# Ordering between the Pool engine's scan products and the next-group weight transposes around the last group of the attention stage

A Trainium2 kernel in raw Bass, reviewed for correctness before it was run.

## The reference

~~~python
import numpy as np
import jax
import jax.numpy as jnp
def _softmax(x, axis=-1):
    return jax.nn.softmax(x, axis=axis)
def _gelu(x):
    return jax.nn.gelu(x, approximate=True)
def _silu(x):
    return jax.nn.silu(x)
def _sigmoid(x):
    return jax.nn.sigmoid(x)
def _layernorm(x, axis=-1, eps=1e-05):
    m = jnp.mean(x, axis=axis, keepdims=True)
    v = jnp.var(x, axis=axis, keepdims=True)
    return (x - m) / jnp.sqrt(v + eps)
def _scatter_add(tgt, idx, src, axis=0):
    return tgt.at[idx].add(src)
def _segment_sum(src, seg, n):
    return jax.ops.segment_sum(src, seg, n)
kernel_name = 'mk_adaln_attn_ffn_d1_seqx_r8_b8c92d'
def setup_inputs(seed: int=0):
    np.random.seed(seed)
    _w = jnp.asarray
    def _rec_inputs():
        import jax
        import jax.numpy as jnp
        _rk = jax.random.key(seed)
        x = -0.000125 + 0.9999 * jax.random.normal(jax.random.fold_in(_rk, 1), (128, 32, 512), jnp.float32)
        _lenS = 32 - jax.random.randint(jax.random.fold_in(_rk, 7), (128,), 0, max(1, 32 // 4) + 1, jnp.int32)
        _lenS2 = 32 - jax.random.randint(jax.random.fold_in(_rk, 8), (128,), 0, max(1, 32 // 4) + 1, jnp.int32)
        cond_128 = 0.0061147 + 1.02565 * jax.random.normal(jax.random.fold_in(_rk, 11), (128, 128), jnp.float32)
        fside_S_0 = -0.022604 + 0.987366 * jax.random.normal(jax.random.fold_in(_rk, 12), (32,), jnp.float32)
        return (x, cond_128, fside_S_0)
    x, cond_128, fside_S_0 = _rec_inputs()
    def _L0_cond_setup():
        import jax, jax.numpy as jnp
        import numpy as np
        K = 8
        T = 1.0
        D_EMBD = 128
        IN_C = 32
        OUT_C = 32
        BS = 32
        H = 512
        HID = 128
        key = jax.random.key(seed)
        ks = jax.random.split(key, 10)
        s = lambda fan_in: 1.0 / np.sqrt(fan_in)
        return {'x': jax.random.normal(ks[0], (BS, IN_C, H), dtype=jnp.float32), 'embedding': jax.random.normal(ks[1], (BS, D_EMBD), dtype=jnp.float32), 'W0': jax.random.normal(ks[2], (D_EMBD, HID), dtype=jnp.float32) * s(D_EMBD), 'b0': jnp.zeros((HID,), dtype=jnp.float32), 'W1': jax.random.normal(ks[3], (HID, HID), dtype=jnp.float32) * s(HID), 'b1': jnp.zeros((HID,), dtype=jnp.float32), 'W2': jax.random.normal(ks[4], (HID, K), dtype=jnp.float32) * s(HID), 'b2': jnp.zeros((K,), dtype=jnp.float32), 'weight': jax.random.normal(ks[5], (K, OUT_C, IN_C, 1), dtype=jnp.float32) * s(IN_C), 'bias_k': jax.random.normal(ks[6], (K, OUT_C), dtype=jnp.float32) * 0.1}
    _L0_cond_all = _L0_cond_setup()
    _L0_cond_in = {k: v for k, v in _L0_cond_all.items() if k in ('W0', 'b0', 'W1', 'b1', 'W2', 'b2', 'weight', 'bias_k')}
    del _L0_cond_all
    def _L0_attn_setup():
        import jax, jax.numpy as jnp
        import numpy as np
        from jax import lax
        H = 64
        P = 64
        N = 128
        G = 8
        K = 4
        D_MODEL = 512
        I = H * P
        GN = G * N
        CONV_DIM = I + 2 * GN
        PROJ = I + CONV_DIM + H
        EPS = 1e-05
        GROUP_SIZE = I // G
        def _reference_tuple_inner(hidden_states, in_proj_w, conv_weight, conv_bias, dt_bias, A_log, D, norm_weight, out_proj_w):
            B, L, _ = hidden_states.shape
            proj = jnp.einsum('bld,pd->blp', hidden_states, in_proj_w)
            gate = proj[..., :I]
            hbc = proj[..., I:I + CONV_DIM]
            dt = proj[..., -H:]
            pad = jnp.pad(hbc, ((0, 0), (K - 1, 0), (0, 0)))
            conv = conv_bias
            for k in range(K):
                conv = conv + pad[:, k:k + L, :] * conv_weight[:, k]
            xBC = jax.nn.silu(conv)
            x = xBC[..., :I].reshape(B, L, H, P)
            Bm = xBC[..., I:I + GN].reshape(B, L, G, N)
            Cm = xBC[..., I + GN:].reshape(B, L, G, N)
            hpg = H // G
            B_h = jnp.repeat(Bm, hpg, axis=2)
            C_h = jnp.repeat(Cm, hpg, axis=2)
            dt_p = jax.nn.softplus(dt + dt_bias)
            A = -jnp.exp(A_log)
            dA = jnp.exp(dt_p * A)
            dtx = dt_p[..., None] * x
            def step(state, inp):
                dA_t, dtx_t, B_t, C_t = inp
                state = state * dA_t[..., None, None] + dtx_t[..., None] * B_t[:, :, None, :]
                y_t = jnp.einsum('bhpn,bhn->bhp', state, C_t)
                return (state, y_t)
            xs = (jnp.moveaxis(dA, 1, 0), jnp.moveaxis(dtx, 1, 0), jnp.moveaxis(B_h, 1, 0), jnp.moveaxis(C_h, 1, 0))
            state0 = jnp.zeros((B, H, P, N), jnp.float32)
            final_state, ys = lax.scan(step, state0, xs)
            y = jnp.moveaxis(ys, 0, 1) + x * D[None, None, :, None]
            y = y.reshape(B, L, I)
            yg = y.reshape(B, L, G, GROUP_SIZE)
            var = jnp.mean(yg * yg, axis=-1, keepdims=True)
            yn = (yg * lax.rsqrt(var + EPS)).reshape(B, L, I) * norm_weight
            yn = yn * jax.nn.silu(gate)
            out = jnp.einsum('bli,di->bld', yn, out_proj_w)
            conv_state_new = jnp.moveaxis(hbc[:, L - (K - 1):, :], 1, 2)
            return (out, conv_state_new, final_state)
        key = jax.random.key(seed)
        ks = jax.random.split(key, 6)
        B, L = (2, 256)
        s = 0.02
        return {'hidden_states': jax.random.normal(ks[0], (B, L, D_MODEL), jnp.float32), 'in_proj_w': jax.random.normal(ks[1], (PROJ, D_MODEL), jnp.float32) * s, 'conv_weight': jax.random.normal(ks[2], (CONV_DIM, K), jnp.float32) * s, 'conv_bias': jnp.zeros((CONV_DIM,), jnp.float32), 'dt_bias': jnp.ones((H,), jnp.float32), 'A_log': jnp.log(jnp.arange(1, H + 1, dtype=jnp.float32)), 'D': jnp.ones((H,), jnp.float32), 'norm_weight': jnp.ones((I,), jnp.float32), 'out_proj_w': jax.random.normal(ks[3], (D_MODEL, I), jnp.float32) * s}
    _L0_attn_all = _L0_attn_setup()
    _L0_attn_in = {k: v for k, v in _L0_attn_all.items() if k in ('in_proj_w', 'conv_weight', 'conv_bias', 'dt_bias', 'A_log', 'D', 'norm_weight', 'out_proj_w')}
    del _L0_attn_all
    def _L0_cond2_setup():
        import jax, jax.numpy as jnp
        import numpy as np
        from jax import lax
        N, C_IN, L = (32, 32, 512)
        C_OUT, K, GROUPS = (32, 9, 4)
        C_DIM, PAD, STRIDE = (128, 4, 1)
        key = jax.random.key(seed)
        k1, k2, k3, k4, k5 = jax.random.split(key, 5)
        x = jax.random.normal(k1, (N, C_IN, L), dtype=jnp.float32)
        c = jax.random.normal(k2, (N, C_DIM), dtype=jnp.float32)
        weight = jax.random.normal(k3, (C_OUT, C_IN // GROUPS, K), dtype=jnp.float32)
        c_weight = jax.random.normal(k4, (C_OUT, C_DIM), dtype=jnp.float32)
        bias = jax.random.normal(k5, (C_OUT,), dtype=jnp.float32)
        return {'x': x, 'c': c, 'weight': weight, 'c_weight': c_weight, 'bias': bias}
    _L0_cond2_all = _L0_cond2_setup()
    _L0_cond2_in = {k: v for k, v in _L0_cond2_all.items() if k in ('weight', 'c_weight')}
    del _L0_cond2_all
    def _L0_ffn_setup():
        import jax, jax.numpy as jnp
        import numpy as np
        B_L, B_H = (4, 8)
        LIN_SLOPE, LIN_INTER, EST_T = (1.0, 0.0, 64.0)
        BATCH, SEQ, IN_F, OUT_F = (4, 256, 512, 512)
        MAX_BITS = 8
        def dequant_kbit(qweight, lut, bit):
            O, I32 = (qweight.shape[1], qweight.shape[2])
            shifts = jnp.arange(32, dtype=jnp.int32)
            idx = jnp.zeros((O, I32 * 32), dtype=jnp.int32)
            for p in range(bit):
                bits = (qweight[p][:, :, None] >> shifts & 1).reshape(O, I32 * 32)
                idx = idx | bits << p
            return jnp.take_along_axis(lut, idx, axis=1)
        key = jax.random.key(seed)
        k = jax.random.split(key, 5)
        x = jax.random.normal(k[0], (BATCH, SEQ, IN_F), dtype=jnp.float32)
        qweight = jax.random.randint(k[1], (MAX_BITS, OUT_F, IN_F // 32), 0, 2147483647, dtype=jnp.int32)
        lut4 = jax.random.normal(k[2], (OUT_F, 2 ** B_L), dtype=jnp.float32) * 0.02
        lut8 = jax.random.normal(k[3], (OUT_F, 2 ** B_H), dtype=jnp.float32) * 0.02
        bias = jax.random.normal(k[4], (OUT_F,), dtype=jnp.float32) * 0.01
        return {'x': x, 'qweight': qweight, 'lut4': lut4, 'lut8': lut8, 'bias': bias}
    _L0_ffn_all = _L0_ffn_setup()
    _L0_ffn_in = {k: v for k, v in _L0_ffn_all.items() if k in ('qweight', 'lut4', 'lut8', 'bias')}
    del _L0_ffn_all
    return {'x': x, 'cond_128': cond_128, 'fside_S_0': fside_S_0, 'L0_cond_W0': _L0_cond_in['W0'], 'L0_cond_b0': _L0_cond_in['b0'], 'L0_cond_W1': _L0_cond_in['W1'], 'L0_cond_b1': _L0_cond_in['b1'], 'L0_cond_W2': _L0_cond_in['W2'], 'L0_cond_b2': _L0_cond_in['b2'], 'L0_cond_weight': _L0_cond_in['weight'], 'L0_cond_bias_k': _L0_cond_in['bias_k'], 'L0_attn_in_proj_w': _L0_attn_in['in_proj_w'], 'L0_attn_conv_weight': _L0_attn_in['conv_weight'], 'L0_attn_conv_bias': _L0_attn_in['conv_bias'], 'L0_attn_dt_bias': _L0_attn_in['dt_bias'], 'L0_attn_A_log': _L0_attn_in['A_log'], 'L0_attn_D': _L0_attn_in['D'], 'L0_attn_norm_weight': _L0_attn_in['norm_weight'], 'L0_attn_out_proj_w': _L0_attn_in['out_proj_w'], 'L0_cond2_weight': _L0_cond2_in['weight'], 'L0_cond2_c_weight': _L0_cond2_in['c_weight'], 'L0_ffn_qweight': _L0_ffn_in['qweight'], 'L0_ffn_lut4': _L0_ffn_in['lut4'], 'L0_ffn_lut8': _L0_ffn_in['lut8'], 'L0_ffn_bias': _L0_ffn_in['bias']}
def reference(x, cond_128, fside_S_0, L0_cond_W0, L0_cond_b0, L0_cond_W1, L0_cond_b1, L0_cond_W2, L0_cond_b2, L0_cond_weight, L0_cond_bias_k, L0_attn_in_proj_w, L0_attn_conv_weight, L0_attn_conv_bias, L0_attn_dt_bias, L0_attn_A_log, L0_attn_D, L0_attn_norm_weight, L0_attn_out_proj_w, L0_cond2_weight, L0_cond2_c_weight, L0_ffn_qweight, L0_ffn_lut4, L0_ffn_lut8, L0_ffn_bias):
    import jax
    import jax.numpy as jnp
    def _L0_cond_ref(x, embedding, W0, b0, W1, b1, W2, b2, weight, bias_k):
        import jax, jax.numpy as jnp
        import numpy as np
        K = 8
        T = 1.0
        D_EMBD = 128
        IN_C = 32
        OUT_C = 32
        BS = 32
        H = 512
        HID = 128
        h = jax.nn.gelu(embedding @ W0 + b0, approximate=False)
        h = jax.nn.gelu(h @ W1 + b1, approximate=False)
        att = jax.nn.softmax((h @ W2 + b2) / T, axis=-1)
        agg_w = jnp.einsum('bk,koi->boi', att, weight[..., 0])
        agg_b = att @ bias_k
        out = jnp.einsum('boi,bih->boh', agg_w, x) + agg_b[:, :, None]
        return out
    def _L0_attn_ref(hidden_states, in_proj_w, conv_weight, conv_bias, dt_bias, A_log, D, norm_weight, out_proj_w):
        import jax, jax.numpy as jnp
        import numpy as np
        from jax import lax
        H = 64
        P = 64
        N = 128
        G = 8
        K = 4
        D_MODEL = 512
        I = H * P
        GN = G * N
        CONV_DIM = I + 2 * GN
        PROJ = I + CONV_DIM + H
        EPS = 1e-05
        GROUP_SIZE = I // G
        def _reference_tuple_inner(hidden_states, in_proj_w, conv_weight, conv_bias, dt_bias, A_log, D, norm_weight, out_proj_w):
            B, L, _ = hidden_states.shape
            proj = jnp.einsum('bld,pd->blp', hidden_states, in_proj_w)
            gate = proj[..., :I]
            hbc = proj[..., I:I + CONV_DIM]
            dt = proj[..., -H:]
            pad = jnp.pad(hbc, ((0, 0), (K - 1, 0), (0, 0)))
            conv = conv_bias
            for k in range(K):
                conv = conv + pad[:, k:k + L, :] * conv_weight[:, k]
            xBC = jax.nn.silu(conv)
            x = xBC[..., :I].reshape(B, L, H, P)
            Bm = xBC[..., I:I + GN].reshape(B, L, G, N)
            Cm = xBC[..., I + GN:].reshape(B, L, G, N)
            hpg = H // G
            B_h = jnp.repeat(Bm, hpg, axis=2)
            C_h = jnp.repeat(Cm, hpg, axis=2)
            dt_p = jax.nn.softplus(dt + dt_bias)
            A = -jnp.exp(A_log)
            dA = jnp.exp(dt_p * A)
            dtx = dt_p[..., None] * x
            def step(state, inp):
                dA_t, dtx_t, B_t, C_t = inp
                state = state * dA_t[..., None, None] + dtx_t[..., None] * B_t[:, :, None, :]
                y_t = jnp.einsum('bhpn,bhn->bhp', state, C_t)
                return (state, y_t)
            xs = (jnp.moveaxis(dA, 1, 0), jnp.moveaxis(dtx, 1, 0), jnp.moveaxis(B_h, 1, 0), jnp.moveaxis(C_h, 1, 0))
            state0 = jnp.zeros((B, H, P, N), jnp.float32)
            final_state, ys = lax.scan(step, state0, xs)
            y = jnp.moveaxis(ys, 0, 1) + x * D[None, None, :, None]
            y = y.reshape(B, L, I)
            yg = y.reshape(B, L, G, GROUP_SIZE)
            var = jnp.mean(yg * yg, axis=-1, keepdims=True)
            yn = (yg * lax.rsqrt(var + EPS)).reshape(B, L, I) * norm_weight
            yn = yn * jax.nn.silu(gate)
            out = jnp.einsum('bli,di->bld', yn, out_proj_w)
            conv_state_new = jnp.moveaxis(hbc[:, L - (K - 1):, :], 1, 2)
            return (out, conv_state_new, final_state)
        return _reference_tuple_inner(hidden_states, in_proj_w, conv_weight, conv_bias, dt_bias, A_log, D, norm_weight, out_proj_w)[0]
    def _L0_cond2_ref(x, c, weight, c_weight, bias):
        import jax, jax.numpy as jnp
        import numpy as np
        from jax import lax
        N, C_IN, L = (32, 32, 512)
        C_OUT, K, GROUPS = (32, 9, 4)
        C_DIM, PAD, STRIDE = (128, 4, 1)
        out = lax.conv_general_dilated(x, weight, window_strides=(STRIDE,), padding=[(PAD, PAD)], dimension_numbers=('NCH', 'OIH', 'NCH'), feature_group_count=GROUPS)
        ctx = jnp.einsum('nd,od->no', c, c_weight)
        out = out + ctx[:, :, None] + bias[None, :, None]
        return out
    def _L0_ffn_ref(x, qweight, lut4, lut8, bias):
        import jax, jax.numpy as jnp
        import numpy as np
        B_L, B_H = (4, 8)
        LIN_SLOPE, LIN_INTER, EST_T = (1.0, 0.0, 64.0)
        BATCH, SEQ, IN_F, OUT_F = (4, 256, 512, 512)
        MAX_BITS = 8
        def dequant_kbit(qweight, lut, bit):
            O, I32 = (qweight.shape[1], qweight.shape[2])
            shifts = jnp.arange(32, dtype=jnp.int32)
            idx = jnp.zeros((O, I32 * 32), dtype=jnp.int32)
            for p in range(bit):
                bits = (qweight[p][:, :, None] >> shifts & 1).reshape(O, I32 * 32)
                idx = idx | bits << p
            return jnp.take_along_axis(lut, idx, axis=1)
        e = jnp.linalg.norm(x, axis=-1) * LIN_SLOPE + LIN_INTER
        mask = e > EST_T
        w_l = dequant_kbit(qweight, lut4, B_L)
        w_h = dequant_kbit(qweight, lut8, B_H)
        y_l = jnp.einsum('bsi,oi->bso', x, w_l)
        y_h = jnp.einsum('bsi,oi->bso', x, w_h)
        y = jnp.where(mask[..., None], y_h, y_l) + bias
        return y
    x = x + _L0_attn_ref(_L0_cond_ref(x, cond_128, L0_cond_W0, L0_cond_b0, L0_cond_W1, L0_cond_b1, L0_cond_W2, L0_cond_b2, L0_cond_weight, L0_cond_bias_k), L0_attn_in_proj_w, L0_attn_conv_weight, L0_attn_conv_bias, L0_attn_dt_bias, L0_attn_A_log, L0_attn_D, L0_attn_norm_weight, L0_attn_out_proj_w)
    x = x + _L0_ffn_ref(_L0_cond2_ref(x, cond_128, L0_cond2_weight, L0_cond2_c_weight, fside_S_0), L0_ffn_qweight, L0_ffn_lut4, L0_ffn_lut8, L0_ffn_bias)
    return x
_drawn_inputs = setup_inputs
def setup_inputs(seed=0):
    import zlib
    import numpy as np
    out = dict(_drawn_inputs(seed))
    spreads = {'L0_cond_b0': (0.0, 0.8),
     'L0_cond_b1': (0.0, 0.8),
     'L0_cond_b2': (0.0, 2.0),
     'L0_attn_conv_bias': (0.0, 0.1),
     'L0_attn_dt_bias': (1.0, 0.6),
     'L0_attn_D': (1.0, 0.6),
     'L0_attn_norm_weight': (1.0, 0.6)}
    factors = {'L0_cond_W0': 4.013,
     'L0_cond_W1': 3.731,
     'L0_cond_W2': 3.563,
     'L0_cond_bias_k': 8.0,
     'L0_attn_conv_weight': 8.0,
     'L0_attn_A_log': 64.0,
     'L0_ffn_bias': 63.846}
    for name, (base, spread) in spreads.items():
        noise = np.random.default_rng([zlib.crc32(name.encode()), seed]).standard_normal(out[name].shape)
        drawn = base * np.exp(spread * noise) if base else spread * noise
        out[name] = jnp.asarray(drawn.astype(out[name].dtype))
    for name, factor in factors.items():
        out[name] = (out[name] * factor).astype(out[name].dtype)
    return out
~~~

## The kernel before

This version failed with a data race:

~~~text
RaceCondition: Single-core race (core 0)
WRITE(segr_83) without proper synchronization with prior op READ(halves0_92) that updates s2_next_turned0 to 896, but this WRITE only waited on s2_next_turned0 >= 880. The prior op is SDMA packets on HWDGE queue of SP (qSPDynamicHW) engines 0,1,2,3,4,5,6,7,8,9,10,11,12,13,14,15 (#939 on engine 0).
Prior Instruction I-1340 :  SP DmaTransposeAnt out=[dt.uint16@turned_halves0_94_set:[[1024, 128], [128, 8], [1, 128]]] in=[dt.uint16@halves0_92_set:[[1024, 128], [1, 1024]]] tile_src_rows=16 tile_src_cols=128  update:S[s2_next_turned0]+=16
Current Instruction I-1905 :  PL TensorTensor wait:S[s2_seg]>=R[Pool_tmp_1902] out=[dt.float32r@segr_83_set:[[2048, 128], [1, 1024]]] in=[dt.float32@adts_76_set:[[64, 128], [1, 32], [0, 32]], dt.float32@mask_le_set:[[32, 128], [0, 32], [1, 32]]] op=AluOpType.mult  update:S[s2_segr]++1
~~~

Parts that the change does not touch are left out, as marked.

~~~python
from contextlib import ExitStack
import concourse.bass as bass
from concourse import mybir
F32 = mybir.dt.float32
F32R = mybir.dt.float32r
I32 = mybir.dt.int32
U8 = mybir.dt.uint8
U16 = mybir.dt.uint16
ALU = mybir.AluOpType
ACT = mybir.ActivationFunctionType
AX = mybir.AxisListType
ds = bass.ds
P = 128
NB, L, DM = 128, 32, 512
TOK = NB * L
BLK = 512
NBLK = TOK // BLK
TT = BLK // P
BT = P // L
KC = DM // P
H, HP, NS, G = 64, 64, 128, 8
INNER = H * HP
GN = G * NS
CONV = INNER + 2 * GN
HG = H // G
GI = INNER // G
CT = GI // P
TAPS = 4
EPS = 1e-5
NEXP = 8
NCODE = 256
OT = DM // P
NIT = G * NBLK
NW4, NW8 = 15, 17
NLOW = 16
KW = 9
R = 4
NQ = (KW - 1 + R - 1) // R + 1
MW = P + NQ - 1
CG = 8
NSQ = 2
NCBQ = KW * R
MASK_T2 = 64.0 * 64.0 * (1.0 + 2.0 ** -23)
DECAY_FLOOR = -200.0
LOGA_CAP = 85.0
PASSES = ((0, 0), (0, 1), (1, 0))
NCV = 2 + CT
NPJ_ALL = NCV + CT
NWC = NCV + CT + KC
SEGB = TT * HG * L // 512
NSTAGE = 4
PREP = 8
NLD, NLD2 = 10, 4
TOP = 163808
LINE = 512
NEARLY = 9
RAW_AT = TOP - 4 * (TOK + 2 * TT * DM)
WT_BYTES = 4 * NPJ_ALL * 2 * DM
HT_BYTES = 4 * 2 * KC * BLK
# ... lines 60 to 62 left out
CTX_AT = X2_AT + 4 * TT * DM
BIAS_AT = CTX_AT + 4 * TOK
PROJ_BANK = (0, 1, 2, 0, 1, 2, 0, 1, 4, 7)
# ... lines 66 to 95 left out
def mix_part(nc, a, sh, ctx):
    def sem(name):
        return ctx.enter_context(nc.semaphore(name))
# ... lines 99 to 148 left out
    TURN = (3, 6, 7, 4, 6, 7, 4, 5, 4, 5, 6, 4, 3, 7)
    TURN_AFTER = (0, 0, 0, 0, 2, 3, 4, 0, 7, 8, 0, 0, 0, 0)
# ... lines 151 to 561 left out
    def vector_part(dve):
        bit_words = bits[:, :, :, :].rearrange("p n t i -> p (n t i)").bitcast(I32)
        WORDS = OT * DM // 4
# ... lines 565 to 726 left out
def attend_part(nc, a, sh, ctx):
    def sem(name):
        return ctx.enter_context(nc.semaphore(name))
# ... lines 730 to 770 left out
    SEG, CB, OUT, SSQ = (4, 5), 3, (4, 5, 6, 7), 3
    scanned = sh.low_banks
    s_raw = [sem(f"s2_raw{u}") for u in range(2)]
    s_nsplit = sem("s2_next_split")
    s_nturn = [sem(f"s2_next_turned{u}") for u in range(2)]
    s_ngo = sem("s2_next_turn_may_start")
    s_nready = sem("s2_next_halves_there")
# ... lines 778 to 825 left out
    NCP, NDP = 6, 3
    NPJ = NCV + CT
# ... lines 828 to 834 left out
            queue.dma_start(cvb[:, lo:lo + n], cb[ds(c0, n * P), :].rearrange("(c p) o -> p (c o)", p=P)).then_inc(s_cvp, 16)
    def first_params(sp):
        sp.sem_inc(s_accst, 16)
        sp.sem_inc(s_ht, 16)
        load_conv_params(0, sp)
        load_d_norm(0, sp)
    sh.first_params = first_params
    def load_d_norm(g, queue):
        for u in range(2):
            queue.dma_start(dsk[u * HP:(u + 1) * HP, :], d_v[u, ds(g, 1), :].to_broadcast([HP, CT])).then_inc(s_dnp, 16)
        queue.dma_start(nw[:, :], nw_v[ds(g, 1)].rearrange("o p c -> p (o c)")).then_inc(s_dnp, 16)
    def sync_part(sp):
        acc_v = sh.acc_d.rearrange("(j t p) d -> j p t d", t=TT, p=P)
        def load_h(j):
            sp.dma_start(ht[:, :, :, :].rearrange("p a k n -> p (a k n)").bitcast(F32), sh.h_d[j]).then_inc(s_ht, 16)
        def load_raw(g, j):
            for u in range(2):
                if j < NBLK - 1:
                    sp.dma_start(stage[u][:, :], weight_rows(a, 2 * j + u, g)).then_inc(s_raw[u], 16)
                else:
                    sp.sem_inc(s_raw[u], 16)
        def store_next(g, j):
            for u in range(2):
                if j > 0:
                    sp.dma_start(sh.wt_d[ds(g, 1), 2 * (j - 1) + u].rearrange("o p n -> p (o n)"),
                                 wnext[:, u, :, :].rearrange("p a n -> p (a n)").bitcast(F32)).then_inc(s_nst, 16)
                else:
                    sp.sem_inc(s_nst, 16)
        def turn_next(it):
            sp.wait_ge(s_nst, 32 * it + 64)
            sp.sem_inc(s_ngo, 1)
            for u in range(2):
                sp.wait_ge(s_nsplit, 2 * it + u + 1)
                sp.sem_inc(s_ngo, 1)
                sp.dma_start_transpose(turned[u][:, :, :], halves[u][:, :, :].rearrange("p a n -> p (a n)")).then_inc(s_nturn[u], 16)
        x_v = a["x"].rearrange("b i d -> (b i) d").rearrange("(j t p) d -> j p t d", t=TT, p=P)
        TURNS_AT = (2, 3, 4, 6)
        def turn_x(it, c):
            if c == 2:
                sp.wait_ge(s_seg, SEGB * it + 2 * SEGB)
                sp.sem_inc(s_xgo, 1)
            sp.wait_ge(s_xsplit, CT * it + c + 1)
            sp.sem_inc(s_xgo, 1)
            sp.dma_start_transpose(thalf[c][:, :, :], xhalf[:, c, :, :].rearrange("p a n -> p (a n)")).then_inc(s_xdma[c], 16)
        def step(g, j, last, first=False):
            it = NBLK * g + j
            over = last and j == NBLK - 1
            nxt = g + 1
            turn = j == NBLK - 1 and not last
            def exchange():
                if not last:
                    sp.wait_ge(s_nlo, 2 * it + 2)
                    sp.sem_inc(s_ngo, 1)
                    load_raw(nxt, j)
                    store_next(g, j)
                sp.wait_ge(s_accst, 16 * it + 16)
                if not first:
                    sp.dma_start(acc[:, :, :], acc_v[j]).then_inc(s_accin, 16)
                else:
                    sp.sem_inc(s_ngo, 1)
            if not turn:
                for c in range(CT):
                    turn_x(it, c)
                exchange()
            if turn:
                sp.wait_ge(s_nst, 32 * it + 32)
                sp.sem_inc(s_ngo, 1)
                for n in range(NPJ - 1):
                    if n in TURNS_AT:
                        turn_x(it, TURNS_AT.index(n))
                    sp.wait_ge(s_proj, NPJ * it + n + 1)
                    sp.dma_start(wt[:, n, :, :, :].rearrange("p a k n -> p (a k n)").bitcast(F32),
                                 sh.wt_d[ds(g, 1), n].rearrange("o p n -> p (o n)")).then_inc(s_wt[n], 16)
                    if n == TURNS_AT[-1]:
                        exchange()
                    if n == NCV:
                        sp.wait_ge(s_conv, NCV * (it + 1))
                        load_conv_params(nxt, sp)
            if over:
                sp.wait_ge(s_proj, NPJ * it + 7)
                sp.dma_start(sh.w4_nat[:, :, :].rearrange("p t i -> p (t i)"), sh.w4_d).then_inc(sh.s_w, 16)
                x2p_v = sh.acc_d.rearrange("(j b i) (s m) -> j s i b m", b=BLK // L, i=L, s=R)
                for h in range(2):
                    bs = slice(h * BLK // L // 2, (h + 1) * BLK // L // 2)
                    for s in range(R):
                        sp.dma_start(sh.x2p0[s * L:(s + 1) * L, bs, 1:1 + P], x2p_v[0, s, :, bs, :]).then_inc(sh.s_x2p[0][h], 16)
                sp.dma_start(sh.x2_0[:, :, :, :].rearrange("p t r m -> p t (r m)"), acc_v[0]).then_inc(sh.s_x2[0], 16)
            sp.wait_ge(s_proj, NPJ * (it + 1))
            if not over:
                load_h((j + 1) % NBLK)
            if first:
                for t in range(TT):
                    sp.wait_ge(s_ulo, CT * it + t + 1)
                    sp.dma_start(z[:, t, :], x_v[j, :, t, :]).then_inc(s_xin[t], 16)
            if not last:
                turn_next(it)
            if over:
                sp.dma_start(sh.ctx_all[:, :], sh.ctxb_d.rearrange("b o -> (b o)").partition_broadcast(P)).then_inc(sh.s_par, 16)
                sp.dma_start(sh.bias[:, :], a["L0_ffn_bias"].partition_broadcast(P)).then_inc(sh.s_par, 16)
            if turn:
                n = NPJ - 1
                sp.dma_start(wt[:, n, :, :, :].rearrange("p a k n -> p (a k n)").bitcast(F32),
                             sh.wt_d[ds(g, 1), n].rearrange("o p n -> p (o n)")).then_inc(s_wt[n], 16)
                sp.wait_ge(s_u, CT * (it + 1))
                load_d_norm(nxt, sp)
                sp.wait_ge(s_out, TT * (it + 1))
                for k in range(KC):
                    sp.dma_start(wot[:, :, :, k * P:(k + 1) * P].rearrange("p a c n -> p (a c) n").bitcast(F32),
                                 sh.wt_d[ds(g, 1), NPJ + k].rearrange("o p (a n) -> p (o a) n", n=P)).then_inc(s_wot, 16)
            sp.wait_ge(s_acc, TT * it + 2 * TT)
            sp.dma_start(acc_v[j], acc[:, :, :]).then_inc(s_accst, 16)
        sp.sem_inc(s_nst, 32)
        sp.wait_ge(sh.s_turned, NWC)
        for j in range(NBLK):
            step(0, j, False, first=True)
        with sp.Fori(1, G - 1) as g:
            for j in range(NBLK):
                step(g, j, False)
        for j in range(NBLK):
            step(G - 1, j, True)
        sp.wait_ge(s_nst, 32 * NBLK * (G - 1) + 32)
    def gpsimd_part(pool):
        def join_next(it):
            for u in range(2):
                pool.wait_ge(s_nturn[u], 16 * it)
                pool.sem_inc(s_nready, 1)
                pool.tensor_copy(stage[u][:, :].bitcast(U16).rearrange("p (n a) -> p a n", a=2),
                                 turned[u][:, :, :].rearrange("p (a k) c -> p a (k c)", a=2)).then_inc(s_njoin, 1)
        def low_next(it):
            for u in range(2):
                pool.wait_ge(s_nhi, 2 * it + u + 1)
                pool.tensor_tensor(wnext[:, u, 1, :], stage[u][:, :], wnext[:, u, 0, :].bitcast(F32),
                                   ALU.subtract).then_inc(s_nlo, 1)
        def scan_products(g, j):
            it = NBLK * g + j
            for half in range(2):
                pool.wait_ge(s_adt, 4 * it + 3 + half)
                pool.wait_ge(s_seg, SEGB * it + SEGB)
                pool.tensor_tensor(segr[:, half, :, :], adts[:, half, :].bitcast(F32).unsqueeze(2).to_broadcast([P, TT * HG, L]),
                                   sh.mask_le[:, :].unsqueeze(1).to_broadcast([P, TT * HG, L]), ALU.mult).then_inc(s_segr, 1)
            pool.wait_ge(s_m, SEGB * it + SEGB)
            pool.sem_inc(s_stepgo, 1)
            pool.tensor_tensor(step_of[:, :, :, :], sh.dt[:, ds(TT * j, TT), ds(HG * g, HG)].unsqueeze(3).to_broadcast([P, TT, HG, L]),
                               sh.mask_le[:, :].unsqueeze(1).unsqueeze(1).to_broadcast([P, TT, HG, L]), ALU.mult).then_inc(s_step, 1)
        def decay_products(g, j):
            it = NBLK * g + j
            pool.wait_ge(s_step, it + 1)
            for q in range(SEGB):
                tiles = slice(q * TT // SEGB, (q + 1) * TT // SEGB)
                pool.wait_ge(s_exp, SEGB * it + q + 1)
                pool.tensor_tensor(decay[:, tiles, :, :], decay[:, tiles, :, :], step_of[:, tiles, :, :], ALU.mult).then_inc(s_stepped, 1)
        def root(it):
            pool.wait_ge(s_rv, it + 2)
            pool.tensor_tensor(r[:, :], rv[:, :], sh.neg_half[:, 0:TT], ALU.pow).then_inc(s_r, 1)
        scan_products(0, 0)
        pool.wait_ge(s_segr, 4)
        pool.memset(sh.cbq[:, :, :, :], 0.0).then_inc(sh.s_mask, 1)
        pool.memset(sh.gmask[:, :], 1.0).then_inc(sh.s_mask, 1)
        v = sh.gmask[:, :].rearrange("p (q o) -> p q o", o=CG)
        for n, (base, step, cm) in enumerate(((0, -CG, 1), (CG - 1, CG, -1))):
            pool.wait_ge(sh.s_mask, n + 2)
            pool.affine_select(out=v, in_=v, compare_op=ALU.is_ge, fill=0.0, base=base,
                               pattern=[[step, P // CG], [0, CG]], channel_multiplier=cm).then_inc(sh.s_mask, 1)
        pool.wait_ge(sh.s_cbn, 16 * R * (L // CG))
        pool.wait_ge(sh.s_mask, 4)
        decay_products(0, 0)
        root(0)
        spread = 0
        for s in range(R):
            join_next(1 + s)
            scan_products(0, 1 + s)
            low_next(1 + s)
            decay_products(0, 1 + s)
            pool.wait_ge(s_nlo, 2 * s + 4)
            pool.wait_ge(s_stepped, SEGB * s + 2 * SEGB)
            rows = slice(s * L, (s + 1) * L)
            same = sh.gmask[rows, rows].rearrange("p (g o) -> p g o", o=CG)
            for q in range(NQ):
                for r_out in range(R):
                    k = R * q + s - r_out
                    if 0 <= k < KW:
                        pool.tensor_tensor(sh.cbq[rows, q, r_out, :].rearrange("p (g o) -> p g o", o=CG),
                                           sh.cbn[rows, :, k].unsqueeze(1).to_broadcast([L, L // CG, CG]), same,
                                           ALU.mult).then_inc(sh.s_cbq, 1)
                        spread += 1
            pool.wait_ge(sh.s_cbq, spread)
            root(1 + s)
        def scan_pass(g, j, prepare):
            if prepare:
                join_next(NBLK * g + j)
            scan_products(g, j)
            if prepare:
                low_next(NBLK * g + j)
            decay_products(g, j)
            root(NBLK * g + j)
        with pool.Fori(1 + R, NBLK) as j:
            scan_pass(0, j, True)
        with pool.Fori(1, G - 1) as g:
            with pool.Fori(0, NBLK) as j:
                scan_pass(g, j, True)
        with pool.Fori(0, NBLK - 1) as j:
            scan_pass(G - 1, j, False)
        scan_products(G - 1, NBLK - 1)
        decay_products(G - 1, NBLK - 1)
        pool.wait_ge(s_proj, NPJ * (NIT - 1) + 7)
        pool.memset(sh.x2p0[:, :, 0:1], 0.0).then_inc(sh.s_halo, 1)
        pool.memset(sh.x2p0[:, :, 1 + P:], 0.0).then_inc(sh.s_halo, 1)
        root(NIT - 1)
    def tensor_part(pe):
        def attend(g, j):
            it = NBLK * g + j
            products = [(l, rr, k) for l, rr in PASSES for k in range(KC)]
            def part_of_project(n, lo, hi):
                pb = bank[PROJ_BANK[n]]
                for q, (l, rr, k) in list(enumerate(products))[lo:hi]:
                    ins = pe.matmul(pb[:, :], wt[:, n, l, k, :], ht[:, rr, k, :], start=(q == 0), stop=(q == len(products) - 1))
                return ins
            def project(n):
                pe.wait_ge(s_wt[n], 16 * g + 16)
                part_of_project(n, 0, len(products)).then_inc(s_proj, 1)
            def scan(c):
                for t in range(TT):
                    for u in range(2):
                        h = 2 * c + u
                        for b in range(BT):
                            rows = slice(b * L, (b + 1) * L)
                            ins = pe.matmul(scanned[u * HP:(u + 1) * HP, b, (c * TT + t) * L:(c * TT + t + 1) * L],
                                            xturn[rows, c, t, u * HP:(u + 1) * HP], m[rows, t, h, :], start=True, stop=True)
                return ins
            def sum_segments():
                pe.wait_ge(s_segr, 2 * it + 4)
                pe.wait_ge(s_acc, TT * it + TT)
                for q in range(SEGB):
                    for half in range(2):
                        ins = pe.matmul(bank[SEG[q]][:, :], sh.mask_gtr[:, :],
                                        segr[:, half, q * 2 * HG:(q + 1) * 2 * HG, :].rearrange("p h l -> p (h l)"),
                                        start=(half == 0), stop=(half == 1))
                    ins.then_inc(s_seg, 1)
            pe.wait_ge(s_ht, 16 * it + 16)
            for n in range(NCV):
                if n == 0:
                    pe.wait_ge(s_y, CT * it + CT)
                elif n >= 3:
                    pe.wait_ge(s_conv, NCV * it + n - 2)
                project(n)
                if n == NCV - 3:
                    sum_segments()
            for c in range(CT - 2):
                pe.wait_ge(s_conv, NCV * it + 4 + c)
                project(NCV + c)
            pe.wait_ge(s_wot, 16 * KC * g + 16 * KC)
            pe.wait_ge(s_silu, NCV * it + NCV)
            pe.wait_ge(s_rv, it + 1)
            for t in range(TT):
                for b in range(BT):
                    cols = slice(t * P + b * L, t * P + (b + 1) * L)
                    ins = pe.matmul(bank[CB][b * L:(b + 1) * L, t * L:(t + 1) * L], xc[:, CT, cols], xc[:, CT + 1, cols],
                                    start=True, stop=True)
            ins.then_inc(s_cb, 1)
            pe.wait_ge(s_exp, SEGB * it + SEGB)
            third = NCV + CT - 2
            pe.wait_ge(s_wt[third], 16 * g + 16)
            part_of_project(third, 0, len(products) // 2)
            pe.wait_ge(s_m, SEGB * it + 2 * SEGB)
            pe.wait_ge(s_xjoin, CT * it + CT)
            pe.wait_ge(s_z, CT * it + CT + 2)
            pe.wait_ge(s_conv, NCV * it + NCV)
            for c in range(CT):
                ins = scan(c)
            ins.then_inc(s_yp, 1)
            part_of_project(third, len(products) // 2, len(products)).then_inc(s_proj, 1)
            project(NCV + CT - 1)
            for c in range(CT):
                if c == CT - 1:
                    pe.wait_ge(s_y, CT * it + 2 * CT)
                    pe.wait_ge(s_sqsum, (CT - 1) * (it + 1))
                    for t in range(TT):
                        ins = pe.transpose(bank[SSQ][:, t * P:(t + 1) * P], y[:, 0, t * P:(t + 1) * P], sh.ident[:, :])
                    ins.then_inc(s_sqturn, 1)
                pe.wait_ge(s_ulo, CT * it + c + 1)
                for t in range(TT):
                    if c == 0 and OUT[t] in PROJ_BANK[NCV + CT - 2:]:
                        pe.wait_ge(s_z, CT * it + CT + 3 + PROJ_BANK[NCV + CT - 2:].index(OUT[t]))
                    for q, (l, rr) in enumerate(PASSES):
                        ins = pe.matmul(bank[OUT[t]][:, :], gy[:, c, l, t * P:(t + 1) * P], wot[:, rr, c, :],
                                        start=(c == 0 and q == 0), stop=(c == CT - 1 and q == 2))
                    if c == CT - 1:
                        ins.then_inc(s_out, 1)
        with pe.Fori(0, G) as g:
            with pe.Fori(0, NBLK) as j:
                attend(g, j)
        pe.wait_ge(s_y, CT * NIT + CT)
        pe.wait_ge(sh.s_cbq, NCBQ)
        pe.wait_ge(sh.s_halo, 2)
        pe.wait_ge(sh.s_x2p[0][0], 16 * R)
        for t in range(2):
            conv2(pe, bank[t], sh.x2p0, sh.cbq, t).then_inc(sh.s_cv, 1)
    def scalar_part(act):
        def attend(g, j, prepare, opening=False):
            it = NBLK * g + j
            def silu(n):
                act.wait_ge(s_conv, NCV * it + n + 1)
                act.activation(xc[:, n, :], xc[:, n, :], ACT.Silu).then_inc(s_silu, 1)
            def gate(c):
                act.wait_ge(s_proj, NPJ * it + NCV + c + 1)
                act.activation(z[:, c, :], bank[PROJ_BANK[NCV + c]][:, :], ACT.Silu).then_inc(s_z, 1)
            def skip(c):
                act.activation(xc[:, c, :], xc[:, c, :], ACT.Copy, scale=dsk[:, c:c + 1]).then_inc(s_skip, 1)
            def high(c):
                act.wait_ge(s_u, CT * it + c + 1)
                act.activation(gy[:, c, 0, :], z[:, c, :], ACT.Copy).then_inc(s_uhi, 1)
            def square(c):
                act.activation(y[:, c, :], y[:, c, :], ACT.Square).then_inc(s_sq, 1)
            def tap(n):
                act.wait_ge(s_proj, NPJ * it + n + 1)
                if n == 0:
                    act.wait_ge(s_cvp, 16 * NCP * g + 16 * NCP)
                act.activation(xc[:, n, :], bank[PROJ_BANK[n]][:, :], ACT.Identity, bias=cvb[:, n:n + 1],
                               scale=cvw[:, n, TAPS - 1:TAPS]).then_inc(s_tap, 1)
            def next_high(u):
                act.wait_ge(s_njoin, 2 * it + u + 1)
                act.wait_ge(s_nst, 32 * it + 32)
                act.activation(wnext[:, u, 0, :], stage[u][:, :], ACT.Copy).then_inc(s_nhi, 1)
            def next_split(u):
                act.wait_ge(s_raw[u], 16 * it + 16)
                act.activation(halves[u][:, :, :], stage[u][:, :].bitcast(U16).rearrange("p (n a) -> p a n", a=2),
                               ACT.Copy).then_inc(s_nsplit, 1)
            act.activation(warm[:, :], sh.ones[:, 0:1], ACT.Silu)
            def split(c):
                act.wait_ge(s_silu, NCV * it + c + 1)
                act.activation(xhalf[:, c, :, :], xc[:, c, :].bitcast(U16).rearrange("p (n a) -> p a n", a=2),
                               ACT.Copy).then_inc(s_xsplit, 1)
            def join_x(c):
                act.wait_ge(s_xdma[c], 16 * it + 16)
                act.activation(xturn[:, c, :, :].rearrange("p t n -> p (t n)").bitcast(U16).rearrange("p (n a) -> p a n", a=2),
                               thalf[c][:, :, :].rearrange("p (a t) n -> p a (t n)", a=2), ACT.Copy).then_inc(s_xjoin, 1)
            tap(0)
            if prepare and not opening:
                next_high(0)
                next_high(1)
            for n in range(1, CT):
                tap(n)
                silu(n - 1)
                split(n - 1)
            for q in range(SEGB):
                act.wait_ge(s_seg, SEGB * it + SEGB + q + 1)
                act.activation(decay[:, 2 * q:2 * q + 2, :, :].rearrange("p t h l -> p (t h l)"),
                               bank[SEG[q]][:, :], ACT.Exp).then_inc(s_exp, 1)
            tap(CT)
            silu(CT - 1)
            tap(CT + 1)
            split(CT - 1)
            silu(CT)
            silu(CT + 1)
            gate(0)
            gate(1)
            join_x(CT - 1)
            act.wait_ge(s_xsplit, CT * it + CT)
            act.wait_ge(s_dnp, 16 * NDP * g + 16 * NDP)
            skip(0)
            skip(1)
            skip(2)
            skip(3)
            gate(2)
            high(0)
            square(0)
            gate(3)
            high(1)
            square(1)
            high(2)
            square(2)
            high(3)
            square(3)
            if prepare:
                next_split(0)
                next_split(1)
            act.wait_ge(s_sqturn, it + 1)
            act.wait_ge(s_rv, it + 1)
            for t in range(TT):
                ins = act.activation(bank[SSQ][:, t * P:(t + 1) * P], bank[SSQ][:, t * P:(t + 1) * P], ACT.Copy, accum_out=ssum[:, t:t + 1])
            ins.then_inc(s_ssq, 1)
        attend(0, 0, True, opening=True)
        with act.Fori(1, NBLK) as j:
            attend(0, j, True)
        with act.Fori(1, G - 1) as g:
            with act.Fori(0, NBLK) as j:
                attend(g, j, True)
        with act.Fori(0, NBLK) as j:
            attend(G - 1, j, False)
    def vector_part(dve):
        lut8 = sh.lut8[:, :, :].rearrange("p t c -> p (t c)").bitcast(I32)
        la, lb, lc, ld = (x[:, :] for x in leaf)
        def attend(wt_tile, gl, j, prepare, first=False):
            g = G // OT * wt_tile + gl
            it = NBLK * g + j
            def w8_step(done):
                dve.wait_ge(s_w8, NW8 * it + done + 1)
            def pair(n, dst, done):
                w8_step(done)
                dve.tensor_scalar(dst.bitcast(I32), sh.mask0[:, wt_tile, :], lut8[:, ds(NLOW * it + 2 * n + 1, 1)],
                                  lut8[:, ds(NLOW * it + 2 * n, 1)], ALU.bitwise_and, ALU.bitwise_xor).then_inc(s_w8, 1)
# ... lines 1236 to 1381 left out
def mix_and_attend(nc, a, sh):
    with ExitStack() as ctx:
        sh.bank = [sh.low_banks[:, n, :] for n in range(BT)] + [ctx.enter_context(nc.psum_tensor(f"bank{n}", [P, 512], F32)) for n in range(BT, 8)]
# ... lines 1385 to 1419 left out
def stage3(nc, a, sh, out):
    with ExitStack() as ctx:
        def sb(name, shape, dt=F32):
            return ctx.enter_context(nc.sbuf_tensor(name, shape, dt))
        def sem(name):
            return ctx.enter_context(nc.semaphore(name))
# ... lines 1426 to 1441 left out
        p_y = [[ctx.enter_context(nc.psum_tensor(f"p_y{u}{q}", [P, 512], F32)) for q in range(2)] for u in range(2)]
        p_tr = p_y[1] + p_ss + p_y[1] + [p_ss[1], p_y[0][1]]
        READ_OUT = (0, 0, 0, 0, 1, 2, 4, 0)
# ... lines 1445 to 1461 left out
        NJJ = NBLK // 2
        TILES = [(u, t) for u in range(2) for t in range(TT)]
# ... lines 1464 to 1654 left out
def build(nc, a, out):
    sh = Shared()
    with ExitStack() as ctx:
        def sb(name, shape, dt=F32):
            return ctx.enter_context(nc.sbuf_tensor(name, shape, dt))
# ... lines 1660 to 1666 left out
        def sem(name):
            return ctx.enter_context(nc.semaphore(name))
# ... lines 1669 to 1678 left out
        sh.low_banks = ctx.enter_context(nc.psum_tensor("low_banks", [P, BT, 512], F32))
# ... lines 1680 to 1697 left out
        def sb2(name, shape, dt=F32):
            return attn.enter_context(nc.sbuf_tensor(name, shape, dt))
# ... lines 1700 to 1712 left out
        sh.h_d = nc.dram_tensor("h_d", (NBLK, P, 2 * KC * BLK), F32).ap()
        sh.acc_d = nc.dram_tensor("acc_d", (TOK, DM), F32).ap()
        sh.aggb_d = nc.dram_tensor("aggb_d", (2, NB, L), F32).ap()
        sh.ctxb_d = nc.dram_tensor("ctxb_d", (NB, L), F32).ap()
        sh.wt_d = nc.dram_tensor("wt_d", (G, NWC, P, 2 * KC * P), F32).ap()
        sh.w4_d = nc.dram_tensor("w4_d", (P, OT * DM), F32).ap()
# ... lines 1719 to 1721 left out
_INS = ["x", "cond_128", "fside_S_0", "L0_cond_W0", "L0_cond_b0", "L0_cond_W1", "L0_cond_b1", "L0_cond_W2", "L0_cond_b2",
# ... lines 1723 to 1725 left out
def kernel(**inputs):
# ... lines 1727 to 1731 left out
    for name in _INS:
        v = np.ascontiguousarray(inputs[name])
        arrays[f"in_{name}"] = v
        aps[name] = nc.dram_tensor(f"in_{name}", v.shape, mybir.dt.from_np(v.dtype), kind="ExternalInput").ap()
    out = nc.dram_tensor("out_0", (NB, L, DM), F32, kind="ExternalOutput").ap()
# ... lines 1737 to 1740 left out
~~~

## The change

While one group of the selective scan runs, the weights of the next group are split into 16-bit halves, transposed by SP DMAs and joined again on Pool. The `halves` buffers share SBUF with `segr`, so Pool may write segment products only once the transposes of the previous trip have landed. In the groups that prepare weights, `join_next` supplies that wait. The last group prepares nothing, so Pool now waits for both transpose semaphores to reach their final count before it enters that group.

~~~diff
--- before.py
+++ after.py
@@ -1031,8 +1031,10 @@
             scan_pass(0, j, True)
         with pool.Fori(1, G - 1) as g:
             with pool.Fori(0, NBLK) as j:
                 scan_pass(g, j, True)
+        for u in range(2):
+            pool.wait_ge(s_nturn[u], 16 * NBLK * (G - 1))
         with pool.Fori(0, NBLK - 1) as j:
             scan_pass(G - 1, j, False)
         scan_products(G - 1, NBLK - 1)
         decay_products(G - 1, NBLK - 1)
~~~

## The check

The check is the build for the chip, then a run in the instruction-level simulator with its race detector on. The run must end, and the outputs must be finite and agree with the reference within bounds. The ways it can end:

A. it passes
B. a data race: two accesses to the same memory (SBUF, PSUM or DRAM) that nothing orders, a PSUM bank conflict among them
C. a semaphore race: a wait that different increments can meet, or an increment or clear that is not ordered with a wait and can change what the wait sees
D. deadlock or hang: instructions wait on each other for ever, whether the build finds the cycle, the simulator stops, or the run times out
E. NaN or inf turns up in an output or on the way
F. wrong values: finite, but they differ from the reference by more than the check allows
G. a read of memory that was never written or still holds another tile's data, or an access out of bounds
H. the build refuses the kernel: no space, an operand or instruction that the hardware rules do not allow, or a check of the builder such as low-precision accumulation
I. the chip stops the program with an error

## The review, before the run

**The reported race, in numbers.** `NBLK` = 4096/512 = 8 and `G` = 8. SP calls `turn_next(it)` for `it` = 0..55, since the last group's steps have `last=True`. Each call adds 16 to each `s_nturn[u]`, so the final value is 16·56 = 896, which is the value in the message. Pool's `join_next(it)` waits for `16 * it` with `it` = 1..55, so its highest wait is 880. `scan_products(7, 0)`, which is `it` = 56, then wrote `segr` with only 880 observed. The new wait is `16 * NBLK * (G - 1)` = 896, for both `u`. It is exactly the wait that `join_next(56)` would have made.

**Is the value reachable and exact?** Only `turn_next` is shown incrementing `s_nturn`. The message ties 896 to the last transpose, so there is no hidden initial increment and no overshoot. Sixteen DMA engines each post one increment, and only the full count means that all data has landed. The wait asks for the full count.

**Deadlock.** The last transposes need these things:
- `s_proj` ≥ 560, which is PE work of trip 55.
- `s_nst` ≥ 32·55+64 = 1824. That is the initial 32 plus 56·32, complete once the trip-55 stores are done.
- `s_nsplit` ≥ 111 and 112, from ACT's `next_split` in trip 55.

The stores need `s_nlo` ≥ 112, which Pool's own `low_next(55)` supplies before the new wait. ACT's `next_split(55)` precedes its `s_ssq` increment. Pool's `root(55)`, which waits `s_rv` ≥ 57, also comes before the new wait. No shown wait on this path needs `scan_products(56)`. The same order, `turn_next(it-1)` before `scan_products(it)`, already ran at every earlier group boundary, for example 47 to 48. Safe.

**Other accesses to the shared bytes.**
- ACT's write of `halves` in trip 55 precedes the DMA through `s_nsplit`, and so precedes the wait. Safe.
- PE's reads of `segr` are covered by `s_seg` ≥ `SEGB*it+SEGB`. Safe.
- Trips 57..63 have no more `next_split` or `turn_next`, so one wait is enough for `halves` and `turned`.
- Skipping the join of turn 55 loses nothing. `load_raw` at `j` = 7 loads no data, and chunks 12 and 13 are stored by `store_next` in that same step.

**Semaphore race.** The change adds no increment. For earlier trips SP learns of Pool's `s_nturn` wait through `s_nlo` before it issues the next transpose. After 896 nothing increments these semaphores.

**Build.** Two constant waits in a row on Pool already occur at `sh.s_cbn` and `sh.s_mask`. A wait directly before a `Fori` is less exercised in the visible code, but it is an ordinary sequencer instruction.

**Values, shapes and NaN.** No data path changes. Pool only starts the last group after a DMA that is already about to finish.

**Least trusted place.** The earlier run stopped at `it` = 56, so the last group and stage 3 have not been seen to run with this layout. In preparing groups, `next_high` waits `s_njoin`, so ACT's `split(0)` and SP's `turn_x(it, 0)` come after the previous transposes. In the last group that chain is absent. `turn_x(56, 2)` and later wait `s_seg` ≥ 116, which follows Pool's new wait through `s_segr` and PE.

`turn_x(56, 0)` and `turn_x(56, 1)` wait only on `s_xsplit`. If `thalf[0]` or `thalf[1]` shared bytes with `turned` or `halves`, a second race would show there. The special `s_seg` wait at `c == 2` suggests that only `thalf[2]` and `thalf[3]` live in the `segr` area, so `thalf[0]` and `thalf[1]` should be clear. The allocation lines are not shown, so this stays open. The overlays loaded in the final step (`sh.x2p0`, `sh.w4_nat`, `sh.ctx_all`) have explicit `s_proj` waits that the change does not alter.

Chances: A 69%, B 16%, C 3%, D 3%, E 1%, F 4%, G 2%, H 1%, I 1%.

Forecast: A.

## The result

The version passed the check. It also gave the right result on a Trainium2 chip.

## Why

The earlier run decides the centre of this. It stopped with a write of `segr` by Pool against a transpose that reads `halves0`. That transpose takes `s2_next_turned0` to 896, and the write had waited only for 880. The change adds a wait on both `s_nturn[u]`, and the run then passes.

**The count.** `NBLK` is 8 and `G` is 8. SP calls `turn_next(it)` in each step with `last` false, which is `it` 0 to 55. Each call adds 16 to each `s_nturn[u]`, so the end value is 56·16 = 896. Pool's `join_next(it)` waits for `16 * it`, and its highest `it` is 55, which gives 880.

Every Pool trip from 1 to 55 gets its ordering as a side effect of the join that precedes `scan_products`. `scan_pass(G - 1, j, False)` drops the join and drops the ordering with it. The new `pool.wait_ge(s_nturn[u], 16 * NBLK * (G - 1))` asks for 896, which is the wait a `join_next(56)` would have made.

The Trainium skill's "DMA: Bandwidth & Descriptors" says that only the full increment of a DMA's semaphore means all its data has landed. The full count is what is awaited.

**No cycle.** The waiter is Pool, after trip 55 and before `scan_products` of trip 56. The holder is `turn_next(55)` on SP, inside `step(6, 7)` and before any step of the last group. Its needs, as far as the printed code shows them, lie before Pool's new wait:
- `s_proj` at 560 is PE's trip 55. PE's `s_segr` wait there is 2·55+4 = 114. The opening `pool.wait_ge(s_segr, 4)` after one `scan_products` shows a start value of 2, so 114 is reached by `scan_products` of trip 55.
- `s_nlo` at 112 comes from Pool's `low_next(55)`. The wait `2 * s + 4` after `low_next(1)` shows two earlier increments from elsewhere.
- `s_nst` at 32·55+64 = 1824 is the initial 32 plus 56·32.
- `s_nsplit` at 112 is ACT's `next_split(1)` in trip 55, which comes before ACT's `s_ssq` increment of that trip.

**One wait is enough.** In the last group ACT runs with `prepare` false, so there is no `next_split`. SP runs with `last` true, so there is no `turn_next`. Nothing touches `halves` through these paths in trips 56 to 63.

**The missing join costs no data.** At `j` = 7 `load_raw` only increments `s_raw`, so turn 55 carries no new weights. `store_next` at that step stores chunks 12 and 13, the last of `NWC` = 14.

**Small slips (not run, except the first).**
- Leaving the wait out is the earlier version: a race.
- A target one trip lower, 880, would be the same race.
- `16 * NBLK * G` = 1024 would never be reached, and Pool would hang.
- Placing the waits after the loop `pool.Fori(0, NBLK - 1)` would leave the racing write of trip 56 ahead of them.

**Not settled.** The report names only `halves0`. Whether `halves1` also overlaps `segr`, and so whether the `u` = 1 wait is needed, was not run. Where `thalf[0]` and `thalf[1]` lie is not shown. The pass says only that the detector found no unordered access there.

## On a chip

The simulator checks the ordering under its own model of the DMAs and engines, so a pass is no proof for the chip; here the version also gave the right result on a Trainium2 chip. That the awaited full count means landed data on silicon rests on the DMA skill page, and the count of 896 rests on the code and the race message.

## The review in hindsight

The forecast was right. The deciding step was the count: 56 transposes per buffer against a highest Pool wait of 880, so that the new wait is "exactly the wait that `join_next(56)` would have made". The second was checking that what `turn_next(55)` needs lies before Pool's new wait, which closed the hang.

The place given least trust, a second race on `thalf[0]` or `thalf[1]` in the last group, did not appear. The review called its own argument there a suggestion and left it open, and the 16% on B reflected that. The run reports no race there but does not show where those buffers lie.

The deadlock step did not write out that PE's `s_segr` wait in trip 55, 114, is met by `scan_products` of trip 55 rather than of trip 56; the visible `pool.wait_ge(s_segr, 4)` shows it. Its appeal to the earlier group boundaries covers the point: had PE's wait needed the next trip's `scan_products`, `join_next(48)` would already have closed the same cycle, and the earlier run got past it.

## What to carry to other kernels

When a loop's last pass skips a step, list the waits inside that step and ask which later accesses relied on them; here the skipped join carried the only wait that ordered `segr` after the last transposes. Put the dropped wait back at the boundary with the producer's final count, worked out from the producer's own trips. Then check that everything the producer needs from the waiter to reach that count, directly or through other engines, comes before the new wait in the waiter's program.
